# A change to a kernel

A Trainium2 kernel in raw Bass. Each change is traced through the code before it is run; then its result is given, and at the end why.

## The inputs

From the reference program:

~~~python
kernel_name = 'mk_xattn_seq_d1_seqx_r2_879c67'
_drawn_inputs = setup_inputs
def setup_inputs(seed: int=0):
    np.random.seed(seed)
    _w = jnp.asarray
    def _rec_inputs():
        import jax
        import jax.numpy as jnp
        _rk = jax.random.key(seed)
        x = 7.22e-05 + 1 * jax.random.normal(jax.random.fold_in(_rk, 1), (32, 256, 1024), jnp.float32)
        _lenS = 256 - jax.random.randint(jax.random.fold_in(_rk, 7), (32,), 0, max(1, 256 // 4) + 1, jnp.int32)
        _lenS2 = 256 - jax.random.randint(jax.random.fold_in(_rk, 8), (32,), 0, max(1, 256 // 4) + 1, jnp.int32)
        _ctx_2048P = jax.random.normal(jax.random.fold_in(_rk, 11), (32, 16, 1024), jnp.float32)
        _ctx_2048c = jax.random.dirichlet(jax.random.fold_in(_rk, 511), 0.3 * jnp.ones((16,), jnp.float32), (32, 256))
        _ctx_2048t = jnp.einsum('bsk,bkd->bsd', _ctx_2048c, _ctx_2048P)
        _ctx_2048t = _ctx_2048t * jax.lax.rsqrt(jnp.mean(jnp.square(_ctx_2048t)) + 1e-12) * 0.953939
        ctx_2048 = 4.13588e-05 + 0.999923 * (_ctx_2048t + 0.3 * jax.random.normal(jax.random.fold_in(_rk, 611), (32, 256, 1024), jnp.float32))
        return (x, ctx_2048)
    x, ctx_2048 = _rec_inputs()
    def _L0_xattn_setup():
        import jax, jax.numpy as jnp
        import numpy as np
        B, C, N = (8, 256, 1024)
        key = jax.random.key(seed)
        ks = jax.random.split(key, 7)
        s = 1.0 / np.sqrt(C)
        return {'x': jax.random.normal(ks[0], (B, C, N), dtype=jnp.float32), 'y': jax.random.normal(ks[1], (B, C, N), dtype=jnp.float32), 'w_qk': jax.random.normal(ks[2], (C, C), dtype=jnp.float32) * s, 'w_v': jax.random.normal(ks[3], (C, C), dtype=jnp.float32) * s, 'b_v': jax.random.normal(ks[4], (C,), dtype=jnp.float32) * s, 'w_t': jax.random.normal(ks[5], (C, C), dtype=jnp.float32) * s, 'b_t': jax.random.normal(ks[6], (C,), dtype=jnp.float32) * s}
    _L0_xattn_all = _L0_xattn_setup()
    _L0_xattn_in = {k: v for k, v in _L0_xattn_all.items() if k in ('w_qk', 'w_v', 'b_v', 'w_t', 'b_t')}
    del _L0_xattn_all
    return {'x': x, 'ctx_2048': ctx_2048, 'L0_xattn_w_qk': _L0_xattn_in['w_qk'], 'L0_xattn_w_v': _L0_xattn_in['w_v'], 'L0_xattn_b_v': _L0_xattn_in['b_v'], 'L0_xattn_w_t': _L0_xattn_in['w_t'], 'L0_xattn_b_t': _L0_xattn_in['b_t']}
def setup_inputs(seed=0):
    import zlib
    import numpy as np
    out = dict(_drawn_inputs(seed))
    spreads = {}
    factors = {}
    for name, (base, spread) in spreads.items():
        noise = np.random.default_rng([zlib.crc32(name.encode()), seed]).standard_normal(out[name].shape)
        drawn = base * np.exp(spread * noise) if base else spread * noise
        out[name] = jnp.asarray(drawn.astype(out[name].dtype))
    for name, factor in factors.items():
        out[name] = (out[name] * factor).astype(out[name].dtype)
    return out
~~~

## The kernel

This version passes the check below. Parts that the changes do not touch are left out, as marked.

~~~python
import concourse.bass as bass
from concourse import mybir
from concourse.alu_op_type import AluOpType as ALU
from contextlib import ExitStack
FP32 = mybir.dt.float32
FP32R = mybir.dt.float32r
ACT = mybir.ActivationFunctionType
AX = mybir.AxisListType
P = 128
Q = 32
BANK = 512
EPS = 1e-07
BIG = 3.0e38
WARM = 4
DMA = 16
Y_A11, Y_A12, Y_A22, Y_S1, Y_S2, Y_S3, Y_S4 = range(7)
B_11, B_N22, B_N21, B_T1, B_T2N, B_T4, B_T3 = range(7)
EV_S1, EV_U2, EV_U3, EV_S5 = range(4)
T_1, T_2N, T_4, T_3 = range(4)
def xattn_kernel(nc: bass.Bass, x: bass.AP, y: bass.AP, w_qk: bass.AP, w_v: bass.AP, b_v: bass.AP,
                 w_t_T: bass.AP, b_t: bass.AP, out: bass.AP):
    B, C, N = x.shape
    KT = C // P
    NT = N // P
    NP = NT // 2
    NH = N // BANK
    def by_channel(ap):
        return ap.rearrange("(k p) n -> p k n", p=P)
# ... lines 29 to 32 left out
    with ctx:
        def sb(name, shape, dt=FP32):
            return ctx.enter_context(nc.sbuf_tensor(name, shape, dt))
        def sem(name):
            return ctx.enter_context(nc.semaphore(name))
        g_hi, g_lo = sb("g_hi", [P, KT, C], FP32R), sb("g_lo", [P, KT, C], FP32R)
        hnT_hi, hnT_lo = sb("hnT_hi", [P, KT, C], FP32R), sb("hnT_lo", [P, KT, C], FP32R)
        wtT_hi, wtT_lo = sb("wtT_hi", [P, KT, C], FP32R), sb("wtT_lo", [P, KT, C], FP32R)
        bv_sb, bt_sb = sb("bv_sb", [P, KT]), sb("bt_sb", [P, KT])
        eps_wb, bias, neg_bias = sb("eps_wb", [P, KT]), sb("bias", [P, KT]), sb("neg_bias", [P, KT])
        same_row = sb("same_row", [P, P])
        zeros = sb("zeros", [P, C])
        x_sb = [sb(f"x_sb{i}", [P, KT, N]) for i in range(2)]
        x_hi = [sb(f"x_hi{i}", [P, KT, N], FP32R) for i in range(2)]
        x_lo = [sb(f"x_lo{i}", [P, KT, N], FP32R) for i in range(2)]
        y_raw = sb("y_raw", [P, 8, BANK])
        y_hi, y_lo = sb("y_hi", [P, 7, BANK], FP32R), sb("y_lo", [P, 7, BANK], FP32R)
        gx_hi, gx_lo = sb("gx_hi", [P, 7, BANK], FP32R), sb("gx_lo", [P, 7, BANK], FP32R)
        neg_b11 = sb("neg_b11", [P, BANK])
        ev = sb("ev", [P, 4, BANK])
        t_raw = ev
        z_hi, z_lo = sb("z_hi", [P, NT, C], FP32R), sb("z_lo", [P, NT, C], FP32R)
# ... lines 55 to 59 left out
        s_part, s_eps, s_inv = (sb(name, [P, N // Q]) for name in ("s_part", "s_eps", "s_inv"))
        neg_max, row_sum, row_inv = (sb(name, [P, NT]) for name in ("neg_max", "row_sum", "row_inv"))
        res = sb("res", [P, KT, N])
        wqk_sb = res[:, 0, 0:KT * C].rearrange("p (k c) -> p k c", k=KT)
        wv_sb = res[:, 0, KT * C:2 * KT * C].rearrange("p (k c) -> p k c", k=KT)
        wtT_sb = res[:, 1, 0:KT * C].rearrange("p (k c) -> p k c", k=KT)
        hnT = res[:, 1, KT * C:2 * KT * C].rearrange("p (k c) -> p k c", k=KT)
        pv = ctx.enter_context(nc.psum_tensor("pv", [P, KT, N], FP32))
        row_a = ctx.enter_context(nc.psum_tensor("row_a", [P, N], FP32))
        row_b = ctx.enter_context(nc.psum_tensor("row_b", [P, N], FP32))
        left, right = slice(0, BANK), slice(BANK, N)
        bank_a, bank_e = row_a[:, left], row_a[:, right]
        bank_c, bank_b = row_b[:, left], row_b[:, right]
        wqk_in, weights_in, y_in = sem("wqk_in"), sem("weights_in"), sem("y_in")
        x_in = [sem(f"x_in{kt}") for kt in range(KT)]
        out_stored = [sem(f"out_stored{mt}") for mt in range(KT)]
        same_row_made, zeros_made = sem("same_row_made"), sem("zeros_made")
        setup_mm, setup_dve = sem("setup_mm"), sem("setup_dve")
        g_done, z_done = sem("g_done"), sem("z_done")
        b_done, e_done, row_a_done, row_b_done = sem("b_done"), sem("e_done"), sem("row_a_done"), sem("row_b_done")
        pv_done, w_done, s_done = sem("pv_done"), sem("w_done"), sem("s_done")
        x_hi_done, y_hi_done, x_biased = sem("x_hi_done"), sem("y_hi_done"), sem("x_biased")
        neg_b11_made, gx_hi_done, t_hi_done = sem("neg_b11_made"), sem("gx_hi_done"), sem("t_hi_done")
        b_copied, e_copied = sem("b_copied"), sem("e_copied")
        exp_done, p_hi_done, z_hi_done = sem("exp_done"), sem("p_hi_done"), sem("z_hi_done")
        gx_lo_done, t_made = sem("gx_lo_done"), sem("t_made")
        max_done, inv_done = sem("max_done"), sem("inv_done")
        p_lo_done, z_lo_done, acc_done = sem("p_lo_done"), sem("z_lo_done"), sem("acc_done")
# ... lines 88 to 91 left out
        summed, t3_made, t_lo_done = sem("summed"), sem("t3_made"), sem("t_lo_done")
        block = ctx.enter_context(nc.Block())
        def run_batches(eng, first, second, middle, last):
            first(0)
            second(1)
            with eng.Fori(0, (B - 4) // 2) as i:
                middle(2 * i + 2, 0)
                middle(2 * i + 3, 1)
            middle(B - 2, 0)
            last(B - 1)
        @block.sync
        def _(sp):
            def load_x(b, par, kt):
                sp.dma_start(x_sb[par][:, kt, :], x_dram[b][:, kt, :]).then_inc(x_in[kt], DMA)
            def load_y(b):
                sp.dma_start(y_raw[:, 0, :], y_dram[b][:, 0, BANK:N]).then_inc(y_in, DMA)
                sp.dma_start(y_raw[:, 2:4, :], y_dram[b][:, 1, :].rearrange("p (h n) -> p h n", h=NH)
                             ).then_inc(y_in, DMA)
                sp.dma_start(y_raw[:, 1, :], y_dram[b][:, 0, 0:BANK]).then_inc(y_in, DMA)
            def store(b, mt):
                sp.wait_ge(out_ready, KT * b + mt + 1)
                sp.dma_start(out_dram[b][:, mt, :], res[:, mt, :]).then_inc(out_stored[mt], DMA)
            def batch(b, par, first=False, last=False):
                if not last:
                    sp.wait_ge(y_hi_done, NP * (b + 1))
                    sp.wait_ge(y_lo_done, NP * (b + 1))
                    load_y(b + 1)
                for t in range(KT):
                    if not first:
                        store(b - 1, t)
                    if not last:
                        load_x(b + 1, 1 - par, t)
# ... lines 124 to 136 left out
        def _(pool):
            def x_low(b, par, kt):
                pool.wait_ge(x_hi_done, KT * b + kt + 1)
                nc.gpsimd.tensor_tensor(x_lo[par][:, kt, :], x_sb[par][:, kt, :],
                                        x_hi[par][:, kt, :].bitcast(FP32), ALU.subtract).then_inc(x_lo_done, 1)
            def y_sums(b):
                pool.wait_ge(y_in, 3 * DMA * (b + 1))
                nc.gpsimd.tensor_tensor(y_raw[:, 4, :], y_raw[:, 0, :], y_raw[:, 3, :], ALU.add).then_inc(summed, 1)
                nc.gpsimd.tensor_tensor(y_raw[:, 6, :], y_raw[:, 0, :], y_raw[:, 1, :], ALU.add).then_inc(summed, 1)
                pool.wait_ge(summed, 4 * b + 1)
                nc.gpsimd.tensor_tensor(y_raw[:, 5, :], y_raw[:, 4, :], y_raw[:, 1, :], ALU.add).then_inc(summed, 1)
                pool.wait_ge(summed, 4 * b + 3)
                nc.gpsimd.tensor_tensor(y_raw[:, 7, :], y_raw[:, 5, :], y_raw[:, 2, :], ALU.add).then_inc(summed, 1)
            def y_low(b, t):
                cols = slice(t * P, (t + 1) * P)
                pool.wait_ge(y_hi_done, NP * b + t + 1)
                nc.gpsimd.tensor_tensor(y_lo[:, :, cols], y_raw[:, 1:8, cols], y_hi[:, :, cols].bitcast(FP32),
                                        ALU.subtract).then_inc(y_lo_done, 1)
            def t_three(b):
                pool.wait_ge(t_made, 3 * b + 2)
                nc.gpsimd.tensor_tensor(t_raw[:, T_3, :], neg_b11[:, :], t_raw[:, T_2N, :],
                                        ALU.subtract).then_inc(t3_made, 1)
            def t_low(b, h):
                pool.wait_ge(t_hi_done, 2 * b + h + 1)
                nc.gpsimd.tensor_tensor(gx_lo[:, 3 + 2 * h:5 + 2 * h, :], t_raw[:, 2 * h:2 * h + 2, :],
                                        gx_hi[:, 3 + 2 * h:5 + 2 * h, :].bitcast(FP32),
                                        ALU.subtract).then_inc(t_lo_done, 1)
            def batch(b, par, last=False):
                if not last:
                    y_sums(b + 1)
                    for t in range(NP - 1):
                        y_low(b + 1, t)
                        if t > 0:
                            x_low(b + 1, 1 - par, t - 1)
                    y_low(b + 1, NP - 1)
                    t_three(b + 1)
                    t_low(b + 1, 0)
                    t_low(b + 1, 1)
            nc.gpsimd.memset(same_row[:, :], 0.0).then_inc(same_row_made, 1)
            for q in range(P // Q):
                pool.wait_ge(same_row_made, q + 1)
                by_quadrant = same_row[:, :].rearrange("p (g i) -> p g i", i=Q)
                nc.gpsimd.affine_select(out=by_quadrant, in_=by_quadrant, compare_op=ALU.not_equal, fill=1.0,
                                        base=-Q * q, pattern=[[0, P // Q], [-1, Q]],
                                        channel_multiplier=1).then_inc(same_row_made, 1)
            x_low(0, 0, 0)
            y_sums(0)
            y_low(0, 0)
            t_three(0)
            t_low(0, 0)
            t_low(0, 1)
            for t in range(1, NP):
                y_low(0, t)
            run_batches(pool, lambda b: batch(b, 0), lambda b: batch(b, 1), batch,
                        lambda b: batch(b, 1, last=True))
        @block.scalar
        def _(act):
            def x_high(b, par, kt, early=False):
                act.wait_ge(x_in[kt], DMA * (b + 1))
                if not early:
                    act.wait_ge(w_done, KT * (b - 1))
                nc.scalar.activation(x_hi[par][:, kt, :], x_sb[par][:, kt, :], ACT.Copy).then_inc(x_hi_done, 1)
            def x_bias(b, par, kt):
                act.wait_ge(x_lo_done, KT * b + kt + 1)
                nc.scalar.activation(x_sb[par][:, kt, :], x_sb[par][:, kt, :], ACT.Identity,
                                     bias=bias[:, kt:kt + 1]).then_inc(x_biased, 1)
            def y_high(b, t, first=False):
                cols = slice(t * P, (t + 1) * P)
                act.wait_ge(summed, 4 * (b + 1))
                if not first:
                    act.wait_ge(row_b_done, NP * (b - 1) + t + 1)
                nc.scalar.activation(y_hi[:, :, cols], y_raw[:, 1:8, cols], ACT.Copy).then_inc(y_hi_done, 1)
            def gx_high(b, first=False):
                act.wait_ge(g_done, 4 * b + 1)
                if not first:
                    act.wait_ge(t3_made, b)
                nc.scalar.activation(neg_b11[:, :], row_b[:, left], ACT.Copy, scale=-1.0).then_inc(neg_b11_made, 1)
                nc.scalar.activation(gx_hi[:, B_11, :], row_b[:, left], ACT.Copy).then_inc(gx_hi_done, 1)
                act.wait_ge(g_done, 4 * b + 3)
                nc.scalar.activation(gx_hi[:, B_N22, :], row_a[:, left], ACT.Copy, scale=-1.0).then_inc(gx_hi_done, 1)
                act.wait_ge(g_done, 4 * b + 4)
                nc.scalar.activation(gx_hi[:, B_N21, :], row_a[:, right], ACT.Copy, scale=-1.0).then_inc(gx_hi_done, 1)
            def t_high(b, h):
                act.wait_ge(t_made, 3 * b + 2 + h)
                if h:
                    act.wait_ge(t3_made, b + 1)
                nc.scalar.activation(gx_hi[:, 3 + 2 * h:5 + 2 * h, :], t_raw[:, 2 * h:2 * h + 2, :],
                                     ACT.Copy).then_inc(t_hi_done, 1)
            def z_high(b, h):
                act.wait_ge(z_done, 2 * b + h + 1)
                src = (row_b, row_a)[h]
                nc.scalar.activation(z_hi[:, h * NP:(h + 1) * NP, :],
                                     src[:, :].rearrange("p (t o) -> p t o", t=NP), ACT.Copy).then_inc(z_hi_done, 1)
            def copy_b(b, t, n, to, scale):
                act.wait_ge(b_done, 3 * (NP * b + t) + n + 1)
                nc.scalar.activation(ev[:, to, :], bank_b, ACT.Copy, scale=scale).then_inc(b_copied, 1)
            def copy_e(b, t):
                act.wait_ge(e_done, NP * b + t + 1)
                nc.scalar.activation(ev[:, EV_S5, :], bank_e, ACT.Copy, scale=-1.0).then_inc(e_copied, 1)
            def exponent(b, t, r):
                j = 2 * t + r
                act.wait_ge(max_done, NT * b + j + 1)
                nc.scalar.activation(p_sb[r][:, :], p_sb[r][:, :], ACT.Exp, scale=-1.0,
                                     bias=neg_max[:, j:j + 1], accum_out=row_sum[:, j:j + 1]).then_inc(exp_done, 1)
            def p_high(b, t, r, first=False):
                j = 2 * t + r
                act.wait_ge(inv_done, NT * b + j + 1)
                if t > 0 or not first:
                    act.wait_ge(pv_done, NT * b + j - 1)
                nc.scalar.activation(p_hi[r][:, :], p_sb[r][:, :], ACT.Copy,
                                     scale=row_inv[:, j:j + 1]).then_inc(p_hi_done, 1)
            def pair(b, par, t, first=False, second=False, last=False):
                if t == 0:
                    act.wait_ge(t_lo_done, 2 * b + 1)
                copy_b(b, t, 0, EV_S1, -1.0)
                if t == 0:
                    copy_b(b, t, 1, EV_U2, -1.0)
                    act.wait_ge(t_lo_done, 2 * b + 2)
                    copy_e(b, t)
                elif t == 1:
                    copy_e(b, t)
                    copy_b(b, t, 1, EV_U2, -1.0)
                    p_high(b, t - 1, 1, first)
                else:
                    p_high(b, t - 1, 1, first)
                    copy_e(b, t)
                    copy_b(b, t, 1, EV_U2, -1.0)
                if t > 0 and not last:
                    y_high(b + 1, t - 1)
                copy_b(b, t, 2, EV_U3, 1.0)
                if t < 2:
                    x_bias(b, par, t)
                elif not last:
                    x_high(b + 1, 1 - par, t - 2, early=first)
                exponent(b, t, 0)
                exponent(b, t, 1)
                p_high(b, t, 0, first)
                if t == NP - 1:
                    p_high(b, t, 1, first)
            def batch(b, par, first=False, last=False):
                for t in range(NP):
                    pair(b, par, t, first, last=last)
                if not last:
                    y_high(b + 1, NP - 1)
                    gx_high(b + 1)
                    t_high(b + 1, 0)
                    t_high(b + 1, 1)
                    z_high(b + 1, 0)
                    z_high(b + 1, 1)
            with nc.allow_non_contiguous_dma(reason="256 biases, once"):
                act.dma_start(bv_sb[:, :], b_v.rearrange("(k p) -> p k", p=P)).then_inc(weights_in, DMA)
                act.dma_start(bt_sb[:, :], b_t.rearrange("(k p) -> p k", p=P)).then_inc(weights_in, DMA)
            for kt in range(KT):
                x_high(0, 0, kt, early=True)
            for t in range(1):
                y_high(0, t, first=True)
            gx_high(0, first=True)
            t_high(0, 0)
            t_high(0, 1)
            for t in range(1, NP):
                y_high(0, t, first=True)
            z_high(0, 0)
            z_high(0, 1)
            act.wait_ge(setup_dve, 7)
            run_batches(act, lambda b: batch(b, 0, first=True), lambda b: batch(b, 1), batch,
                        lambda b: batch(b, 1, last=True))
        @block.vector
        def _(dve):
            setup_steps = [0]
            def setup(ins):
                setup_steps[0] += 1
                ins.then_inc(setup_dve, 1)
                dve.wait_ge(setup_dve, setup_steps[0])
            def b_low(b, k, of, src, sign):
                dve.wait_ge(gx_hi_done, 3 * b + k + 1)
                hi = gx_hi[:, of, :].bitcast(FP32)
                if sign > 0:
                    nc.vector.tensor_tensor(gx_lo[:, of, :], src, hi, ALU.subtract).then_inc(gx_lo_done, 1)
                else:
                    nc.vector.scalar_tensor_tensor(out=gx_lo[:, of, :], in0=src, scalar=-1.0, in1=hi, op0=ALU.mult,
                                                   op1=ALU.subtract).then_inc(gx_lo_done, 1)
            def gx_parts(b):
                b_low(b, 0, B_11, row_b[:, left], 1)
                dve.wait_ge(neg_b11_made, b + 1)
                dve.wait_ge(g_done, 4 * b + 2)
                nc.vector.tensor_tensor(t_raw[:, T_1, :], row_b[:, right], neg_b11[:, :],
                                        ALU.add).then_inc(t_made, 1)
                dve.wait_ge(t_made, 3 * b + 1)
                dve.wait_ge(gx_hi_done, 3 * b + 2)
                nc.vector.tensor_tensor(t_raw[:, T_2N, :], t_raw[:, T_1, :], row_a[:, left],
                                        ALU.subtract).then_inc(t_made, 1)
                b_low(b, 1, B_N22, row_a[:, left], -1)
                dve.wait_ge(t_made, 3 * b + 2)
                dve.wait_ge(gx_hi_done, 3 * b + 3)
                nc.vector.scalar_tensor_tensor(out=t_raw[:, T_4, :], in0=row_a[:, right], scalar=-1.0,
                                               in1=t_raw[:, T_2N, :], op0=ALU.mult,
                                               op1=ALU.subtract).then_inc(t_made, 1)
                b_low(b, 2, B_N21, row_a[:, right], -1)
            def z_low(b, h):
                dve.wait_ge(z_hi_done, 2 * b + h + 1)
                rows = slice(h * NP, (h + 1) * NP)
                src = (row_b, row_a)[h]
                nc.vector.tensor_tensor(z_lo[:, rows, :], src[:, :].rearrange("p (t o) -> p t o", t=NP),
                                        z_hi[:, rows, :].bitcast(FP32), ALU.subtract).then_inc(z_lo_done, 1)
            def energy_out(b, t, r):
                j = 2 * t + r
                if r == 0:
                    dve.wait_ge(row_a_done, NP * b + t + 1)
                    dve.wait_ge(b_copied, 3 * (NP * b + t) + 2)
                else:
                    dve.wait_ge(row_b_done, NP * b + t + 1)
                    dve.wait_ge(b_copied, 3 * (NP * b + t) + 3)
                    dve.wait_ge(e_copied, NP * b + t + 1)
                if b > 0 or t > 0:
                    dve.wait_ge(acc_done, NT * b + j - 1)
                    dve.wait_ge(p_lo_done, NT * b + j - 1)
                nc.vector.tensor_tensor_reduce(out=p_sb[r][:, :], in0=(row_a, row_b)[r][:, :],
                                               in1=ev[:, 2 * r:2 * r + 2, :].rearrange("p k n -> p (k n)"),
                                               scale=1.0, scalar=BIG, op0=ALU.add, op1=ALU.min,
                                               accum_out=neg_max[:, j:j + 1]).then_inc(max_done, 1)
            def row_inverse(b, t, r):
                j = 2 * t + r
                dve.wait_ge(exp_done, NT * b + j + 1)
                nc.vector.reciprocal(row_inv[:, j:j + 1], row_sum[:, j:j + 1]).then_inc(inv_done, 1)
            def column_sum(b, t, r):
                j = 2 * t + r
                inv = row_inv[:, j:j + 1]
                dve.wait_ge(inv_done, NT * b + j + 1)
                if j == 0:
                    nc.vector.tensor_scalar(colsum[:, :], p_sb[r][:, :], inv, None, ALU.mult).then_inc(acc_done, 1)
                else:
                    dve.wait_ge(acc_done, NT * b + j)
                    nc.vector.scalar_tensor_tensor(out=colsum[:, :], in0=p_sb[r][:, :], scalar=inv,
                                                   in1=colsum[:, :], op0=ALU.mult,
                                                   op1=ALU.add).then_inc(acc_done, 1)
            def p_low(b, t, r):
                j = 2 * t + r
                dve.wait_ge(p_hi_done, NT * b + j + 1)
                nc.vector.scalar_tensor_tensor(out=p_lo[r][:, :], in0=p_sb[r][:, :], scalar=row_inv[:, j:j + 1],
                                               in1=p_hi[r][:, :].bitcast(FP32), op0=ALU.mult,
                                               op1=ALU.subtract).then_inc(p_lo_done, 1)
# ... lines 378 to 384 left out
            def col_inverse(b):
# ... lines 386 to 390 left out
                nc.vector.transpose(turn_buf[:, :].rearrange("p (t q) -> p t q", q=Q),
                                    s_inv[:, :].rearrange("p (t a) -> p t a", a=1)
                                    .to_broadcast([P, N // Q, Q])).then_inc(s_spread, 1)
            def scale(b, mt):
                dve.wait_ge(s_spread, b + 1)
                dve.wait_ge(pv_done, NT * (b + 1))
                nc.vector.scalar_tensor_tensor(out=pv[:, mt, :], in0=pv[:, mt, :], scalar=eps_wb[:, mt:mt + 1],
                                               in1=turn_buf[:, :], op0=ALU.add,
                                               op1=ALU.mult).then_inc(scaled, 1)
            def finish(b, mt):
                dve.wait_ge(w_done, KT * b + mt + 1)
                dve.wait_ge(x_biased, KT * b + mt + 1)
                if b > 0:
                    dve.wait_ge(out_stored[mt], DMA * b)
                nc.vector.scalar_tensor_tensor(out=res[:, mt, :], in0=pv[:, mt, :], scalar=neg_bias[:, mt:mt + 1],
                                               in1=x_sb[b % 2][:, mt, :], op0=ALU.max,
                                               op1=ALU.add).then_inc(out_ready, 1)
            def pair(b, t):
                if t == 0 and b > 0:
                    finish(b - 1, 0)
                energy_out(b, t, 0)
                energy_out(b, t, 1)
                row_inverse(b, t, 0)
                column_sum(b, t, 0)
                if t == 0 and b > 0:
                    finish(b - 1, 1)
                row_inverse(b, t, 1)
                column_sum(b, t, 1)
                p_low(b, t, 0)
                p_low(b, t, 1)
            def batch(b):
                for t in range(NP):
                    pair(b, t)
                turn(b)
                if b < B - 1:
                    gx_parts(b + 1)
                col_inverse(b)
                scale(b, 0)
                scale(b, 1)
                if b < B - 1:
                    z_low(b + 1, 0)
                    z_low(b + 1, 1)
            nc.vector.memset(zeros[:, :], 0.0).then_inc(zeros_made, 1)
            dve.wait_ge(setup_mm, 1)
            g_ps = pv[:, 0, 0:KT * C].rearrange("p (k c) -> p k c", k=KT)
            setup(nc.vector.tensor_copy(g_hi[:, :, :], g_ps))
            setup(nc.vector.tensor_tensor(g_lo[:, :, :], g_ps, g_hi[:, :, :].bitcast(FP32), ALU.subtract))
            dve.wait_ge(x_hi_done, KT)
            nc.vector.tensor_tensor(x_lo[0][:, KT - 1, :], x_sb[0][:, KT - 1, :],
                                    x_hi[0][:, KT - 1, :].bitcast(FP32), ALU.subtract).then_inc(x_lo_done, 1)
            gx_parts(0)
            dve.wait_ge(setup_mm, 2)
            h_ps = pv[:, 0, KT * C:2 * KT * C].rearrange("p (k c) -> p k c", k=KT)
            wb_ps = pv[:, 1, 0:KT]
            setup(nc.vector.tensor_scalar(hnT, h_ps, -1.0, None, ALU.mult))
            setup(nc.vector.tensor_copy(hnT_hi[:, :, :], hnT))
            setup(nc.vector.tensor_tensor(hnT_lo[:, :, :], hnT, hnT_hi[:, :, :].bitcast(FP32), ALU.subtract))
            setup(nc.vector.tensor_scalar(eps_wb[:, :], wb_ps, EPS, None, ALU.mult))
            dve.wait_ge(weights_in, 4 * DMA)
            setup(nc.vector.tensor_tensor(bias[:, :], bt_sb[:, :], wb_ps, ALU.subtract))
            setup(nc.vector.tensor_scalar(neg_bias[:, :], bias[:, :], -1.0, None, ALU.mult))
            setup(nc.vector.tensor_copy(wtT_hi[:, :, :], wtT_sb))
            setup(nc.vector.tensor_tensor(wtT_lo[:, :, :], wtT_sb, wtT_hi[:, :, :].bitcast(FP32), ALU.subtract))
            z_low(0, 0)
            z_low(0, 1)
            for b in range(B):
                batch(b)
            finish(B - 1, 0)
            finish(B - 1, 1)
        @block.tensor
        def _(pe):
            def cols_of(h):
                return slice(h * BANK, (h + 1) * BANK)
            def rows_of(tile):
                return slice(tile * P, (tile + 1) * P)
            def product(dst, t, ya, gb, start):
                for n, (a, g) in enumerate(((y_hi, gx_hi), (y_hi, gx_lo), (y_lo, gx_hi))):
                    last = nc.tensor.matmul(dst, a[:, ya, rows_of(t)], g[:, gb, :], start=start and n == 0,
                                            stop=n == 2, skip_group_check=not start)
                return last
            def p1(b, t):
                pe.wait_ge(y_lo_done, NP * b + t + 1)
                if t == 0:
                    pe.wait_ge(gx_lo_done, 3 * b + 1)
                    pe.wait_ge(z_lo_done, 2 * b + 1)
                else:
                    pe.wait_ge(max_done, NT * b + 2 * t)
                product(bank_b, t, Y_A11, B_11, True).then_inc(b_done, 1)
            def p6(b, t):
                if t == 0:
                    pe.wait_ge(t_lo_done, 2 * b + 1)
                pe.wait_ge(b_copied, 3 * (NP * b + t) + 1)
                product(bank_b, t, Y_S2, B_T2N, False).then_inc(b_done, 1)
            def p7(b, t):
                if t == 0:
                    pe.wait_ge(t_lo_done, 2 * b + 2)
                pe.wait_ge(b_copied, 3 * (NP * b + t) + 2)
                product(bank_b, t, Y_S3, B_T3, False).then_inc(b_done, 1)
            def p5(b, t):
                if t == 0:
                    pe.wait_ge(z_lo_done, 2 * b + 2)
                product(bank_e, t, Y_S1, B_T1, True).then_inc(e_done, 1)
            def p3(b, t):
                if t == 0:
                    pe.wait_ge(gx_lo_done, 3 * b + 3)
                pe.wait_ge(e_copied, NP * b + t + 1)
                return product(bank_e, t, Y_S4, B_N22, False)
            def p2(b, t):
                return product(bank_a, t, Y_A12, B_N21, True)
            def p4(b, t):
                product(bank_c, t, Y_A22, B_T4, True).then_inc(row_b_done, 1)
            def g_block(par, k):
                half, h, dst = ((0, 0, bank_c), (0, 1, bank_b), (1, 1, bank_a), (1, 0, bank_e))[k]
                for kt in range(KT):
                    for n, (g, v) in enumerate(((g_hi, x_hi), (g_lo, x_hi), (g_hi, x_lo))):
                        last = nc.tensor.matmul(dst, g[:, kt, rows_of(half)], v[par][:, kt, cols_of(h)],
                                                start=(kt == 0 and n == 0), stop=(kt == KT - 1 and n == 2))
                last.then_inc(g_done, 1)
            def z_half(par, h):
                dst = (row_b, row_a)[h]
                for i in range(NP):
                    for kt in range(KT):
                        for n, (v, w) in enumerate(((x_hi, hnT_hi), (x_hi, hnT_lo), (x_lo, hnT_hi))):
                            last = nc.tensor.matmul(dst[:, i * C:(i + 1) * C], v[par][:, kt, rows_of(h * NP + i)],
                                                    w[:, kt, :], start=(kt == 0 and n == 0),
                                                    stop=(kt == KT - 1 and n == 2))
                last.then_inc(z_done, 1)
            def w_block(par, mt, h):
                for kt in range(KT):
                    for n, (w, v) in enumerate(((wtT_hi, x_hi), (wtT_lo, x_hi), (wtT_hi, x_lo))):
# ... lines 521 to 523 left out
                return last
            def w_half(b, par, k):
                mt, h = k // NH, k % NH
                if h == 0:
                    pe.wait_ge(scaled, KT * b + mt + 1)
                last = w_block(par, mt, h)
                if h == NH - 1:
                    last.then_inc(w_done, 1)
            def pv_pass(b, t, r, n, first=False):
                j = t + NP * r
                z, p = ((z_hi, p_hi), (z_lo, p_hi), (z_hi, p_lo))[n]
                if n != 1:
                    pe.wait_ge((p_hi_done, None, p_lo_done)[n], NT * b + 2 * t + r + 1)
                for mt in range(KT):
                    if t + r + n == 0 and not first:
                        pe.wait_ge(out_ready, KT * (b - 1) + mt + 1)
                    for h in range(NH):
                        last = nc.tensor.matmul(pv[:, mt, cols_of(h)], z[:, j, rows_of(mt)], p[r][:, cols_of(h)],
                                                start=(t + r + n == 0), stop=(t == NP - 1 and r == 1 and n == 2))
                if n == 2:
                    last.then_inc(pv_done, 1)
            def add_quadrants(b):
                pe.wait_ge(s_parted, b + 1)
                nc.tensor.matmul(row_a[:, 0:N // Q], same_row[:, :], s_part[:, :],
                                 start=True, stop=True).then_inc(s_done, 1)
            def first_pair(b, par, first=False):
                p1(b, 0)
                if not first:
                    w_half(b - 1, 1 - par, 0)
                p6(b, 0)
                p5(b, 0)
                if not first:
                    w_half(b - 1, 1 - par, 1)
                p7(b, 0)
                p3(b, 0)
                p2(b, 0).then_inc(row_a_done, 1)
                p4(b, 0)
                if not first:
                    w_half(b - 1, 1 - par, 2)
                    w_half(b - 1, 1 - par, 3)
            def next_pair(b, t, first=False):
                p1(b, t)
                p5(b, t)
                p2(b, t)
                p6(b, t)
                pv_pass(b, t - 1, 0, 0, first)
                p7(b, t)
                p3(b, t).then_inc(row_a_done, 1)
                p4(b, t)
                pv_pass(b, t - 1, 0, 1)
                pv_pass(b, t - 1, 0, 2)
                for n in range(3):
                    pv_pass(b, t - 1, 1, n)
            def batch(b, par, first=False, last=False):
                first_pair(b, par, first)
                for t in range(1, NP):
                    next_pair(b, t, first)
                if not last:
                    pe.wait_ge(x_lo_done, KT * (b + 2))
                    pe.wait_ge(max_done, NT * (b + 1))
                    for k in range(4):
                        g_block(1 - par, k)
                for r in range(2):
                    for n in range(3):
                        pv_pass(b, NP - 1, r, n)
                if not last:
                    pe.wait_ge(gx_lo_done, 3 * (b + 2))
                add_quadrants(b)
                if not last:
                    z_half(1 - par, 0)
                    pe.wait_ge(s_guarded, b + 1)
                    z_half(1 - par, 1)
            pe.wait_ge(zeros_made, 1)
            for _ in range(WARM):
                nc.tensor.matmul(pv[:, 1, BANK:BANK + C], zeros[:, 0:P], zeros[:, :], start=True, stop=True)
            pe.wait_ge(wqk_in, DMA)
            for ct in range(KT):
                for kt in range(KT):
                    last = nc.tensor.matmul(pv[:, 0, ct * C:(ct + 1) * C], wqk_sb[:, kt, rows_of(ct)],
                                            wqk_sb[:, kt, :], start=(kt == 0), stop=(kt == KT - 1))
            last.then_inc(setup_mm, 1)
            pe.wait_ge(setup_dve, 2)
            pe.wait_ge(x_lo_done, KT)
            for k in range(4):
                g_block(0, k)
            pe.wait_ge(weights_in, 4 * DMA)
            for ct in range(KT):
                for kt in range(KT):
                    nc.tensor.matmul(pv[:, 0, KT * C + ct * C:KT * C + (ct + 1) * C], wv_sb[:, kt, rows_of(ct)],
                                     wtT_sb[:, kt, :], start=(kt == 0), stop=(kt == KT - 1))
            for mt in range(KT):
                for kt in range(KT):
                    last = nc.tensor.matmul(pv[:, 1, mt:mt + 1], wtT_sb[:, kt, rows_of(mt)], bv_sb[:, kt:kt + 1],
                                            start=(kt == 0), stop=(kt == KT - 1))
            last.then_inc(setup_mm, 1)
            pe.wait_ge(setup_dve, 5)
            pe.wait_ge(gx_lo_done, 3)
            z_half(0, 0)
            z_half(0, 1)
            pe.wait_ge(setup_dve, 7)
            pe.wait_ge(same_row_made, P // Q + 1)
            run_batches(pe, lambda b: batch(b, 0, first=True), lambda b: batch(b, 1), batch,
                        lambda b: batch(b, 1, last=True))
            for k in range(4):
                w_half(B - 1, 1, k)
def kernel(x, ctx_2048, L0_xattn_w_qk, L0_xattn_w_v, L0_xattn_b_v, L0_xattn_w_t, L0_xattn_b_t):
# ... lines 630 to 638 left out
    for name, value in given.items():
        a = np.ascontiguousarray(value)
        arrays[name] = a
        aps.append(nc.dram_tensor(name, a.shape, mybir.dt.from_np(a.dtype), kind="ExternalInput").ap())
    aps.append(nc.dram_tensor("out", arrays["x"].shape, FP32, kind="ExternalOutput").ap())
# ... lines 644 to 647 left out
~~~

## The check

Each version is built for the chip and then run in the instruction-level simulator with its race detector on. The run must end, and the outputs must be finite and agree with the reference within bounds. A version can fail by a data race, a semaphore race, a deadlock, NaN or inf, wrong values, a read of memory that it has not written, or a refusal by the build. The simulator fills memory that was never written with NaN and refuses most reads of bytes that still belong to an earlier tile.

## Change 1, to the kernel above

~~~diff
--- before.py
+++ after.py
@@ -12,6 +12,7 @@
 EPS = 1e-07
 BIG = 3.0e38
 WARM = 4
+KEEP = 5
 DMA = 16
 Y_A11, Y_A12, Y_A22, Y_S1, Y_S2, Y_S3, Y_S4 = range(7)
 B_11, B_N22, B_N21, B_T1, B_T2N, B_T4, B_T3 = range(7)
@@ -63,7 +64,6 @@
         wqk_sb = res[:, 0, 0:KT * C].rearrange("p (k c) -> p k c", k=KT)
         wv_sb = res[:, 0, KT * C:2 * KT * C].rearrange("p (k c) -> p k c", k=KT)
         wtT_sb = res[:, 1, 0:KT * C].rearrange("p (k c) -> p k c", k=KT)
-        hnT = res[:, 1, KT * C:2 * KT * C].rearrange("p (k c) -> p k c", k=KT)
         pv = ctx.enter_context(nc.psum_tensor("pv", [P, KT, N], FP32))
         row_a = ctx.enter_context(nc.psum_tensor("row_a", [P, N], FP32))
         row_b = ctx.enter_context(nc.psum_tensor("row_b", [P, N], FP32))
@@ -75,6 +75,7 @@
         out_stored = [sem(f"out_stored{mt}") for mt in range(KT)]
         same_row_made, zeros_made = sem("same_row_made"), sem("zeros_made")
         setup_mm, setup_dve = sem("setup_mm"), sem("setup_dve")
+        setup_y = sem("setup_y")
         g_done, z_done = sem("g_done"), sem("z_done")
         b_done, e_done, row_a_done, row_b_done = sem("b_done"), sem("e_done"), sem("row_a_done"), sem("row_b_done")
         pv_done, w_done, s_done = sem("pv_done"), sem("w_done"), sem("s_done")
@@ -180,10 +181,11 @@
                                         base=-Q * q, pattern=[[0, P // Q], [-1, Q]],
                                         channel_multiplier=1).then_inc(same_row_made, 1)
             x_low(0, 0, 0)
-            y_sums(0)
+            pool.wait_ge(y_in, 3 * DMA)
+            nc.gpsimd.tensor_tensor(y_raw[:, 6, :], y_raw[:, 0, :], y_raw[:, 1, :], ALU.add).then_inc(summed, 1)
             y_low(0, 0)
             t_three(0)
-            t_low(0, 0)
+            pool.wait_ge(t_lo_done, 1)
             t_low(0, 1)
             for t in range(1, NP):
                 y_low(0, t)
@@ -212,6 +214,8 @@
                     act.wait_ge(t3_made, b)
                 nc.scalar.activation(neg_b11[:, :], row_b[:, left], ACT.Copy, scale=-1.0).then_inc(neg_b11_made, 1)
                 nc.scalar.activation(gx_hi[:, B_11, :], row_b[:, left], ACT.Copy).then_inc(gx_hi_done, 1)
+                if first:
+                    y_high(0, 0, first=True)
                 act.wait_ge(g_done, 4 * b + 3)
                 nc.scalar.activation(gx_hi[:, B_N22, :], row_a[:, left], ACT.Copy, scale=-1.0).then_inc(gx_hi_done, 1)
                 act.wait_ge(g_done, 4 * b + 4)
@@ -222,11 +226,11 @@
                     act.wait_ge(t3_made, b + 1)
                 nc.scalar.activation(gx_hi[:, 3 + 2 * h:5 + 2 * h, :], t_raw[:, 2 * h:2 * h + 2, :],
                                      ACT.Copy).then_inc(t_hi_done, 1)
-            def z_high(b, h):
+            def z_high(b, h, first=False):
                 act.wait_ge(z_done, 2 * b + h + 1)
-                src = (row_b, row_a)[h]
+                src = pv[:, h, :] if first else (row_b, row_a)[h][:, :]
                 nc.scalar.activation(z_hi[:, h * NP:(h + 1) * NP, :],
-                                     src[:, :].rearrange("p (t o) -> p t o", t=NP), ACT.Copy).then_inc(z_hi_done, 1)
+                                     src.rearrange("p (t o) -> p t o", t=NP), ACT.Copy).then_inc(z_hi_done, 1)
             def copy_b(b, t, n, to, scale):
                 act.wait_ge(b_done, 3 * (NP * b + t) + n + 1)
                 nc.scalar.activation(ev[:, to, :], bank_b, ACT.Copy, scale=scale).then_inc(b_copied, 1)
@@ -253,6 +257,9 @@
                     copy_b(b, t, 1, EV_U2, -1.0)
                     act.wait_ge(t_lo_done, 2 * b + 2)
                     copy_e(b, t)
+                    if first:
+                        y_high(0, 2, first=True)
+                        z_high(0, 0, first=True)
                 elif t == 1:
                     copy_e(b, t)
                     copy_b(b, t, 1, EV_U2, -1.0)
@@ -264,12 +271,17 @@
                 if t > 0 and not last:
                     y_high(b + 1, t - 1)
                 copy_b(b, t, 2, EV_U3, 1.0)
+                if t == 0 and first:
+                    y_high(0, 3, first=True)
+                    act.wait_ge(setup_dve, 7)
                 if t < 2:
                     x_bias(b, par, t)
                 elif not last:
                     x_high(b + 1, 1 - par, t - 2, early=first)
                 exponent(b, t, 0)
                 exponent(b, t, 1)
+                if t == 0 and first:
+                    z_high(0, 1, first=True)
                 p_high(b, t, 0, first)
                 if t == NP - 1:
                     p_high(b, t, 1, first)
@@ -288,16 +300,10 @@
                 act.dma_start(bt_sb[:, :], b_t.rearrange("(k p) -> p k", p=P)).then_inc(weights_in, DMA)
             for kt in range(KT):
                 x_high(0, 0, kt, early=True)
-            for t in range(1):
-                y_high(0, t, first=True)
             gx_high(0, first=True)
             t_high(0, 0)
+            y_high(0, 1, first=True)
             t_high(0, 1)
-            for t in range(1, NP):
-                y_high(0, t, first=True)
-            z_high(0, 0)
-            z_high(0, 1)
-            act.wait_ge(setup_dve, 7)
             run_batches(act, lambda b: batch(b, 0, first=True), lambda b: batch(b, 1), batch,
                         lambda b: batch(b, 1, last=True))
         @block.vector
@@ -335,8 +341,8 @@
             def z_low(b, h):
                 dve.wait_ge(z_hi_done, 2 * b + h + 1)
                 rows = slice(h * NP, (h + 1) * NP)
-                src = (row_b, row_a)[h]
-                nc.vector.tensor_tensor(z_lo[:, rows, :], src[:, :].rearrange("p (t o) -> p t o", t=NP),
+                src = (row_b, row_a)[h][:, :] if b > 0 else pv[:, h, :]
+                nc.vector.tensor_tensor(z_lo[:, rows, :], src.rearrange("p (t o) -> p t o", t=NP),
                                         z_hi[:, rows, :].bitcast(FP32), ALU.subtract).then_inc(z_lo_done, 1)
             def energy_out(b, t, r):
                 j = 2 * t + r
@@ -410,8 +416,16 @@
                     finish(b - 1, 0)
                 energy_out(b, t, 0)
                 energy_out(b, t, 1)
+                if t == 0 and b == 0:
+                    z_low(0, 0)
+                if t == 1 and b == 0:
+                    setup(nc.vector.tensor_copy(wtT_hi[:, :, :], wtT_sb))
+                    setup(nc.vector.tensor_tensor(wtT_lo[:, :, :], wtT_sb, wtT_hi[:, :, :].bitcast(FP32),
+                                                  ALU.subtract))
                 row_inverse(b, t, 0)
                 column_sum(b, t, 0)
+                if t == 0 and b == 0:
+                    z_low(0, 1)
                 if t == 0 and b > 0:
                     finish(b - 1, 1)
                 row_inverse(b, t, 1)
@@ -438,21 +452,26 @@
             dve.wait_ge(x_hi_done, KT)
             nc.vector.tensor_tensor(x_lo[0][:, KT - 1, :], x_sb[0][:, KT - 1, :],
                                     x_hi[0][:, KT - 1, :].bitcast(FP32), ALU.subtract).then_inc(x_lo_done, 1)
+            dve.wait_ge(y_in, 3 * DMA)
+            nc.vector.tensor_tensor(y_raw[:, 4, :], y_raw[:, 0, :], y_raw[:, 3, :], ALU.add).then_inc(setup_y, 1)
+            dve.wait_ge(setup_y, 1)
+            nc.vector.tensor_tensor(y_raw[:, 5, :], y_raw[:, 4, :], y_raw[:, 1, :], ALU.add).then_inc(setup_y, 1)
+            dve.wait_ge(setup_y, 2)
+            nc.vector.tensor_tensor(y_raw[:, 7, :], y_raw[:, 5, :], y_raw[:, 2, :], ALU.add).then_inc(summed, 3)
             gx_parts(0)
+            dve.wait_ge(t_hi_done, 1)
+            nc.vector.tensor_tensor(gx_lo[:, 3:5, :], t_raw[:, 0:2, :], gx_hi[:, 3:5, :].bitcast(FP32),
+                                    ALU.subtract).then_inc(t_lo_done, 1)
             dve.wait_ge(setup_mm, 2)
             h_ps = pv[:, 0, KT * C:2 * KT * C].rearrange("p (k c) -> p k c", k=KT)
             wb_ps = pv[:, 1, 0:KT]
-            setup(nc.vector.tensor_scalar(hnT, h_ps, -1.0, None, ALU.mult))
-            setup(nc.vector.tensor_copy(hnT_hi[:, :, :], hnT))
-            setup(nc.vector.tensor_tensor(hnT_lo[:, :, :], hnT, hnT_hi[:, :, :].bitcast(FP32), ALU.subtract))
-            setup(nc.vector.tensor_scalar(eps_wb[:, :], wb_ps, EPS, None, ALU.mult))
+            setup(nc.vector.tensor_scalar(hnT_hi[:, :, :], h_ps, -1.0, None, ALU.mult))
+            setup(nc.vector.scalar_tensor_tensor(out=hnT_lo[:, :, :], in0=h_ps, scalar=-1.0,
+                                                 in1=hnT_hi[:, :, :].bitcast(FP32), op0=ALU.mult, op1=ALU.subtract))
             dve.wait_ge(weights_in, 4 * DMA)
             setup(nc.vector.tensor_tensor(bias[:, :], bt_sb[:, :], wb_ps, ALU.subtract))
             setup(nc.vector.tensor_scalar(neg_bias[:, :], bias[:, :], -1.0, None, ALU.mult))
-            setup(nc.vector.tensor_copy(wtT_hi[:, :, :], wtT_sb))
-            setup(nc.vector.tensor_tensor(wtT_lo[:, :, :], wtT_sb, wtT_hi[:, :, :].bitcast(FP32), ALU.subtract))
-            z_low(0, 0)
-            z_low(0, 1)
+            setup(nc.vector.tensor_scalar(eps_wb[:, :], wb_ps, EPS, None, ALU.mult))
             for b in range(B):
                 batch(b)
             finish(B - 1, 0)
@@ -468,11 +487,12 @@
                     last = nc.tensor.matmul(dst, a[:, ya, rows_of(t)], g[:, gb, :], start=start and n == 0,
                                             stop=n == 2, skip_group_check=not start)
                 return last
-            def p1(b, t):
+            def p1(b, t, first=False):
                 pe.wait_ge(y_lo_done, NP * b + t + 1)
                 if t == 0:
-                    pe.wait_ge(gx_lo_done, 3 * b + 1)
-                    pe.wait_ge(z_lo_done, 2 * b + 1)
+                    pe.wait_ge(gx_lo_done, 3 * b + (3 if first else 1))
+                    if not first:
+                        pe.wait_ge(z_lo_done, 2 * b + 1)
                 else:
                     pe.wait_ge(max_done, NT * b + 2 * t)
                 product(bank_b, t, Y_A11, B_11, True).then_inc(b_done, 1)
@@ -486,8 +506,10 @@
                     pe.wait_ge(t_lo_done, 2 * b + 2)
                 pe.wait_ge(b_copied, 3 * (NP * b + t) + 2)
                 product(bank_b, t, Y_S3, B_T3, False).then_inc(b_done, 1)
-            def p5(b, t):
-                if t == 0:
+            def p5(b, t, first=False):
+                if t == 0 and first:
+                    pe.wait_ge(t_lo_done, 1)
+                elif t == 0:
                     pe.wait_ge(z_lo_done, 2 * b + 2)
                 product(bank_e, t, Y_S1, B_T1, True).then_inc(e_done, 1)
             def p3(b, t):
@@ -499,15 +521,16 @@
                 return product(bank_a, t, Y_A12, B_N21, True)
             def p4(b, t):
                 product(bank_c, t, Y_A22, B_T4, True).then_inc(row_b_done, 1)
+            g_blocks = ((0, 0, bank_c), (0, 1, bank_b), (1, 1, bank_a), (1, 0, bank_e))
             def g_block(par, k):
-                half, h, dst = ((0, 0, bank_c), (0, 1, bank_b), (1, 1, bank_a), (1, 0, bank_e))[k]
+                half, h, dst = g_blocks[k]
                 for kt in range(KT):
                     for n, (g, v) in enumerate(((g_hi, x_hi), (g_lo, x_hi), (g_hi, x_lo))):
                         last = nc.tensor.matmul(dst, g[:, kt, rows_of(half)], v[par][:, kt, cols_of(h)],
                                                 start=(kt == 0 and n == 0), stop=(kt == KT - 1 and n == 2))
                 last.then_inc(g_done, 1)
-            def z_half(par, h):
-                dst = (row_b, row_a)[h]
+            def z_half(par, h, first=False):
+                dst = pv[:, h, :] if first else (row_b, row_a)[h][:, :]
                 for i in range(NP):
                     for kt in range(KT):
                         for n, (v, w) in enumerate(((x_hi, hnT_hi), (x_hi, hnT_lo), (x_lo, hnT_hi))):
@@ -535,7 +558,9 @@
                 if n != 1:
                     pe.wait_ge((p_hi_done, None, p_lo_done)[n], NT * b + 2 * t + r + 1)
                 for mt in range(KT):
-                    if t + r + n == 0 and not first:
+                    if t + r + n == 0 and first:
+                        pe.wait_ge(z_lo_done, mt + 1)
+                    elif t + r + n == 0:
                         pe.wait_ge(out_ready, KT * (b - 1) + mt + 1)
                     for h in range(NH):
                         last = nc.tensor.matmul(pv[:, mt, cols_of(h)], z[:, j, rows_of(mt)], p[r][:, cols_of(h)],
@@ -546,21 +571,30 @@
                 pe.wait_ge(s_parted, b + 1)
                 nc.tensor.matmul(row_a[:, 0:N // Q], same_row[:, :], s_part[:, :],
                                  start=True, stop=True).then_inc(s_done, 1)
-            def first_pair(b, par, first=False):
+            def very_first_pair():
+                p1(0, 0, first=True)
+                p2(0, 0)
+                p5(0, 0, first=True)
+                p6(0, 0)
+                pe.wait_ge(setup_dve, 4)
+                z_half(0, 0, first=True)
+                p7(0, 0)
+                p3(0, 0).then_inc(row_a_done, 1)
+                p4(0, 0)
+                pe.wait_ge(setup_dve, 7)
+                z_half(0, 1, first=True)
+            def first_pair(b, par):
                 p1(b, 0)
-                if not first:
-                    w_half(b - 1, 1 - par, 0)
+                w_half(b - 1, 1 - par, 0)
                 p6(b, 0)
                 p5(b, 0)
-                if not first:
-                    w_half(b - 1, 1 - par, 1)
+                w_half(b - 1, 1 - par, 1)
                 p7(b, 0)
                 p3(b, 0)
                 p2(b, 0).then_inc(row_a_done, 1)
                 p4(b, 0)
-                if not first:
-                    w_half(b - 1, 1 - par, 2)
-                    w_half(b - 1, 1 - par, 3)
+                w_half(b - 1, 1 - par, 2)
+                w_half(b - 1, 1 - par, 3)
             def next_pair(b, t, first=False):
                 p1(b, t)
                 p5(b, t)
@@ -575,7 +609,10 @@
                 for n in range(3):
                     pv_pass(b, t - 1, 1, n)
             def batch(b, par, first=False, last=False):
-                first_pair(b, par, first)
+                if first:
+                    very_first_pair()
+                else:
+                    first_pair(b, par)
                 for t in range(1, NP):
                     next_pair(b, t, first)
                 if not last:
@@ -602,10 +639,21 @@
                     last = nc.tensor.matmul(pv[:, 0, ct * C:(ct + 1) * C], wqk_sb[:, kt, rows_of(ct)],
                                             wqk_sb[:, kt, :], start=(kt == 0), stop=(kt == KT - 1))
             last.then_inc(setup_mm, 1)
+            for _ in range(KEEP):
+                nc.tensor.matmul(pv[:, 1, BANK:BANK + C], zeros[:, 0:P], zeros[:, :], start=True, stop=True)
             pe.wait_ge(setup_dve, 2)
+            for kt in range(KT):
+                pe.wait_ge(x_hi_done, kt + 1)
+                for half, h, dst in g_blocks:
+                    for n, g in enumerate((g_hi, g_lo)):
+                        nc.tensor.matmul(dst, g[:, kt, rows_of(half)], x_hi[0][:, kt, cols_of(h)],
+                                         start=(kt == 0 and n == 0), stop=False)
             pe.wait_ge(x_lo_done, KT)
-            for k in range(4):
-                g_block(0, k)
+            for half, h, dst in g_blocks:
+                for kt in range(KT):
+                    last = nc.tensor.matmul(dst, g_hi[:, kt, rows_of(half)], x_lo[0][:, kt, cols_of(h)],
+                                            start=False, stop=(kt == KT - 1))
+                last.then_inc(g_done, 1)
             pe.wait_ge(weights_in, 4 * DMA)
             for ct in range(KT):
                 for kt in range(KT):
@@ -616,11 +664,6 @@
                     last = nc.tensor.matmul(pv[:, 1, mt:mt + 1], wtT_sb[:, kt, rows_of(mt)], bv_sb[:, kt:kt + 1],
                                             start=(kt == 0), stop=(kt == KT - 1))
             last.then_inc(setup_mm, 1)
-            pe.wait_ge(setup_dve, 5)
-            pe.wait_ge(gx_lo_done, 3)
-            z_half(0, 0)
-            z_half(0, 1)
-            pe.wait_ge(setup_dve, 7)
             pe.wait_ge(same_row_made, P // Q + 1)
             run_batches(pe, lambda b: batch(b, 0, first=True), lambda b: batch(b, 1), batch,
                         lambda b: batch(b, 1, last=True))
~~~

### Trace

1. The hunks, in order.
 - `KEEP = 5` is added, the `hnT` view in `res[:, 1, ...]` is removed, and semaphore `setup_y` is added.
 - Pool start: it keeps only the `y_raw` row 6 sum. `t_low(0, 0)` becomes a wait on `t_lo_done` 1.
 - ACT: `y_high(0, 0..3)` is spread over `gx_high`, the prologue and pair 0. `z_high(0, h)` moves into pair 0 and reads `pv[:, h, :]`. The `setup_dve` 7 wait moves before `x_bias`.
 - DVE: it takes rows 4, 5, 7 (`setup_y`, then `summed` +3) and the first t_low. `hnT_hi`/`hnT_lo` come straight from PSUM, setup is reordered, the `wtT` split moves to pair 1, and `z_low(0, h)` moves into pair 0.
 - PE: waits in `p1`, `p5` and `pv_pass` change for batch 0. `very_first_pair`, KEEP matmuls and a split g computation are added, and z goes to `pv`.

2. `summed`. Can `y_high(0, 0)` pass before all sums exist? Pool adds 1 and DVE adds 3, so 4 needs both. DVE chains row 4 to row 5 by `wait_ge(setup_y, 1)` and row 5 to row 7 by `wait_ge(setup_y, 2)`, so the +3 covers all three rows. Both engines wait for `y_in` 48. The formulas match `y_sums`: 4=0+3, 5=4+1, 6=0+1, 7=5+2. In batch 1, Pool's wait for 5 comes after `y_low(0, 0)`, which waited for `y_hi_done` 1 and so for `summed` 4; the base is settled. The Trainium skill's overview says compute semaphores step by 1. An increment of 3 is unusual against that line, though `then_inc` takes a count; this is a residual build doubt.

3. `t_lo_done` and the alias `t_raw = ev`. Pool waits for 1 (DVE's) before its own h=1 increment, so 1 means half 0 and 2 means both. The early `copy_b` writes `ev[0]` and `ev[1]` after `t_lo_done` 1. Formerly that also followed Pool's `t_three`, which reads `T_2N` in `ev[1]`. Can ACT now overwrite `ev[1]` while `t_three` reads it? ACT's `t_high(0, 1)` has `act.wait_ge(t3_made, b + 1)` = 1 before the batches start. DVE's T_4 reads the same row, and `t_made` 3 is waited there as well. Rows 2 and 3 are written only after `t_lo_done` 2. No overlap.

4. Prologue order. ACT does x_high twice, neg_b11 and B_11 (`g_done` 1), `y_high(0, 0)` (needs DVE's sums, placed before `gx_parts(0)`), N22, N21, `t_high(0, 0)` at `t_made` 2, `y_high(0, 1)`, then `t_high(0, 1)` at `t_made` 3 and `t3_made` 1. DVE's `gx_parts` needs `gx_hi_done` 1, 2, 3, all supplied before `t_high`; its new t_low then waits for `t_hi_done` 1. Pool: `y_low(0, 0)` needs `y_hi_done` 1, `t_three` needs `t_made` 2, then `t_lo_done` 1, then `t_hi_done` 2. Each supplier is ahead of its waiter; no cycle.

5. Split g matmuls. Four groups are open, but in four banks: c, b, a, e. Does a later start clear a partial sum? `start=(kt == 0 and n == 0)` occurs once per bank, and the Trainium skill's PSUM page makes the clear bank-wide, so other banks keep their bits. The x_lo matmuls use `start=False` and stop at kt=1. `x_hi_done` kt+1 guards each x_hi; `x_lo_done` 2 guards x_lo. `g_done` still rises in order c, b, a, e, as `gx_parts` and `gx_high` expect. KEEP writes `pv[:, 1, 512:768]`, while DVE reads g from `pv[:, 0, 0:512]`, another bank.

6. Setup counts. 1 g_hi, 2 g_lo, 3 hnT_hi, 4 hnT_lo, 5 bias, 6 neg_bias, 7 eps_wb, 8 and 9 wtT. Each new hnT instruction has one PSUM input, and the second's other input is SBUF `hnT_hi`, completed by the wait inside `setup`. PE's `setup_dve` 4 covers both hnT tensors and the last reads of `pv[:, 0, :]`. Its 7 covers bias and eps_wb, which read `pv[:, 1, 0:2]`, before `z_half(0, 1)` overwrites that bank. ACT's 7 comes before `x_bias` reads `bias`. `wtT_sb` lies in `res`, first overwritten by `finish(0, ...)` at the next batch, after 8 and 9 on the same engine, which waits for both. PE's first `w_half` waits for `scaled` 1, later on DVE. Nothing reads wtT too early.

7. `very_first_pair`. `p1` waits for `gx_lo_done` 3: DVE has finished reading the four g banks, and each `b_low` waited for ACT's copy. So bank_b, then bank_a (`p2`) and bank_e (`p5`), are free. `p5` waits for `t_lo_done` 1, which provides T_1; `p6` uses T_2N, the same half. `p7` waits for `t_lo_done` 2, which also gives `p4` its T_4. `p3` adds to bank_e after `e_copied` 1; nothing has restarted that bank. `row_a_done` is now on `p3`; `p2` was issued earlier, and the Trainium skill's TensorE page has matmuls complete in program order, so both halves of row_a are ready.

8. Progress in pair 0. ACT: b copy 1, b copy 2, e copy, y_high 2, z_high 0, b copy 3, y_high 3, x_bias, exps 0 and 1, z_high 1, p_high. PE: p1, p2, p5, p6 (`b_copied` 1), z half 0, p7 (`b_copied` 2), p3, p4, z half 1. Could z_high 0 hold p7? Its z_done 1 comes before p7, and p7's two copies precede z_high. DVE: energies 0 and 1, z_low 0, inverse and column sum 0, z_low 1, inverse 1. z_high 1 waits for exp 1, which waits for `max_done` 2, already past on DVE. `p_high` needs `inv_done` 1, which precedes z_low 1. No cycle.

9. z through `pv`. ACT reads `pv[:, 0, :]` after `z_done` 1, DVE after `z_hi_done` 1; PE meanwhile writes row banks or `pv[:, 1, :]`. The first `pv_pass` waits for `z_lo_done` mt+1 before writing `pv[:, mt]`: 1 frees plane 0, 2 frees plane 1. z_hi and z_lo tile 0 are in half 0, ready at 1; r=1 reads tile 4, after both waits. Starting groups per bank then discards old z. From batch 1, z uses the rows again on all three engines, and counts 3 and 4 follow.

10. y and x tails. `p1(0, 1)` needs `y_lo_done` 2, supplied before the pair. `y_high(0, 2)` and `y_high(0, 3)` precede ACT's pair 1, whose `y_high(1, 0)` waits for `summed` 8. SP loads y only at `y_hi_done` 4 and `y_lo_done` 4, so `y_raw` is not overwritten early. `x_bias(0, ..)` with `x_lo_done` 1 or 2: PE had waited for 2 before raising any `g_done`, so both subtractions are finished. The middle loop trips (b=2, 3 onward) and the last use `first_pair` with its original w_half order; DVE's `b == 0` tests are on Python integers.

11. Lines left out in `turn`, `col_inverse`, `w_block`, `kernel` and the initial loads are not altered by the diff; they are not judged.

12. No certain fault is found. The riskiest access is batch 0's z in `pv`, closed by `pe.wait_ge(z_lo_done, mt + 1)`; next is the `ev` alias, closed by ACT's `t3_made` wait. The increment of 3 is the remaining doubt. The forecast is that the version should pass.

Verdict before the run: it passes the check (chance of passing: 88 in 100).

### Result

The version passed the check.

## Why change 1 passed

A near version failed with a semaphore race:

~~~text
SemaphoreRace: Pool (I-222) increments semaphore 150:t_lo_done from 1 to 2 and is not ordered after Activation (I-438)'s wait for it >= 1, which can be met by DVE (I-1302) (incremented it to 1) and also by this update: on hardware the wait may pass after either.
~~~

From that version to this one:

~~~diff
--- before.py
+++ after.py
@@ -186,4 +186,5 @@
             y_low(0, 0)
             t_three(0)
+            pool.wait_ge(t_lo_done, 1)
             t_low(0, 1)
             for t in range(1, NP):
~~~

`t_lo_done` is the place most easily broken. Change 1 gives its first increment to DVE, after `gx_parts(0)`, while its second stays with Pool's `t_low(0, 1)`. Two engines now raise one semaphore, and ACT's `act.wait_ge(t_lo_done, 2 * b + 1)` at `t == 0` asks only for 1, which either increment alone could supply. If Pool's came first, 1 would not mean that DVE's `gx_lo[:, 3:5, :]` is written and its read of `t_raw[:, 0:2, :]` finished, and `copy_b` then overwrites those `ev` rows.

Pool's line `pool.wait_ge(t_lo_done, 1)` keeps its increment behind DVE's, so 1 means half 0 and 2 means both. The near version differs only by lacking that line. Its message names this semaphore: Pool (I-222) increments 1 to 2, unordered with Activation (I-438)'s wait for >= 1, which DVE (I-1302) can also meet. The wait is likely the one in `pair`. The rule, that a wait must not be meetable by different unordered increments, comes from the message. Before change 1 Pool made both increments itself, `t_low(0, 0)` then `t_low(0, 1)`, each completing its own half in that order.

The trace in hindsight. The forecast was right. Step 3 decided it: Pool waits for DVE's 1 before its own increment, so 1 means half 0 and 2 both. It did not spell out that a wait for 1 could otherwise be met by Pool. Step 2's `summed` reasoning holds: both increments are needed for 4, and `y_low(0, 0)` follows that. The pass settles for this checker step 2's doubt over `.then_inc(summed, 3)`; nothing about the chip is settled. Step 11 left the unprinted lines unjudged, and no finding rested on them.

To carry over. When a change splits the increments of one counting semaphore between two engines, check each intermediate value that is waited for: if either increment alone could supply it and the waiting engine is not already ordered after one of them, the later increment must be ordered after the earlier one, as `pool.wait_ge(t_lo_done, 1)` does here, or after the wait for that value.
